# A change to a kernel

A Trainium2 kernel in raw Bass. Each change is traced through the code before it is run; then its result is given, and at the end why.

## The inputs

From the reference program:

~~~python
kernel_name = 'mk_metaformer_d2_conv_nhwc768_r4_4c4161'
~~~

The reference program's inputs, by name, type and shape:

~~~text
x: float32 [8, 16, 16, 192]
L0_conv_qkv_w: float32 [576, 192]
L0_conv_qkv_b: float32 [576]
L0_conv_proj_w: float32 [192, 192]
L0_conv_proj_b: float32 [192]
L0_conv_rel_pos_h: float32 [27, 16]
L0_conv_rel_pos_w: float32 [27, 16]
L0_ffn_in_weight: float32 [768, 192]
L0_ffn_in_bias: float32 [768]
L0_ffn_out_weight: float32 [768, 192]
L1_conv_w1: complex64 [4, 48, 48]
L1_conv_b1: complex64 [4, 48]
L1_conv_w2: complex64 [4, 48, 48]
L1_conv_b2: complex64 [4, 48]
L1_conv_Wb: float32 [192, 192]
L1_conv_bb: float32 [192]
L1_ffn_gate_w: float32 [8, 192]
L1_ffn_w1: float32 [8, 192, 768]
L1_ffn_b1: float32 [8, 768]
L1_ffn_w2: float32 [8, 768, 192]
L1_ffn_b2: float32 [8, 192]
~~~

## The kernel

This version passes the check below. Parts that the changes do not touch are left out, as marked.

~~~python
from contextlib import ExitStack
import concourse.bass as bass
from concourse import mybir
F32 = mybir.dt.float32
BF16 = mybir.dt.bfloat16
I32 = mybir.dt.int32
ALU = mybir.AluOpType
ACT = mybir.ActivationFunctionType
X = mybir.AxisListType.X
ds = bass.ds
P = 128
NIMG = 8
SIDE = 16
TOK = SIDE * SIDE
NTOK = NIMG * TOK
NT = NTOK // P
D = 192
C = 96
WS = 14
WIN = WS * WS
NH = 12
HD = 16
NPAIR = NH // 2
MAINC = WS * SIDE
EDGE = TOK - WIN
PAD0 = P
PAD1 = WIN - PAD0
KBLK = TOK + PAD1
KCOLS = PAD0 + NIMG * KBLK
HALF = 64
KROWS = HALF + 48
AUG = 48
BLK = 48
CPLX = HALF + BLK
HID = 768
HT = HID // P
FREQ = SIDE * (SIDE // 2 + 1)
FT = FREQ // 2
NE = 8
NTILE = 39
CAP = NTOK + P
FREE = NE * CAP
GROUPS = NT // 4
# ... lines 44 to 53 left out
MAX_BANKS = (0, 1, 7)
SCORE_BANKS = (2, 3, 4)
LINKS = 31
EARLY = 9
# ... lines 58 to 65 left out
def metaformer(nc, a, out):
    with ExitStack() as ctx:
        def sb(name, shape, dt=F32, stack=ctx):
            return stack.enter_context(nc.sbuf_tensor(name, shape, dt))
        def sem(name):
            return ctx.enter_context(nc.semaphore(name))
        def dram(name, shape, dt=F32):
            return nc.dram_tensor(name, shape, dt, kind="Internal").ap()
        ps = ctx.enter_context(nc.psum_tensor("ps", [P, 8, 512], F32))
        q_d = [dram(f"q_d{k}", (D, NTOK), dt) for k, dt in enumerate((F32, BF16))]
        k_d = [dram(f"k_d{k}", (D, KCOLS), dt) for k, dt in enumerate((F32, BF16))]
        rel_d = [[dram(f"rel{r}_d{k}", (NH * WS, NTOK), dt) for r in "hw"] for k, dt in enumerate((F32, BF16))]
        o_d = dram("o_d", (D, NTOK))
        xs_d = dram("xs_d", (FREE + P, DX))
        x = sb("x", [P, NT, D])
        ident = sb("ident", [P, P])
        stat = sb("stat", [P, NT, 6])
        mv = sb("mv", [P, NT, 2])
        rstd = sb("rstd", [P, NT])
# ... lines 85 to 89 left out
        qa = sb("qa", [KROWS, 2, NTOK], stack=att)
        qb = sb("qb", [KROWS, 2, NTOK], BF16, stack=att)
        ka = sb("ka", [KROWS, 2, KCOLS], stack=att)
        kb = sb("kb", [KROWS, 2, KCOLS], BF16, stack=att)
        negm = sb("negm", [P, 2, 32], stack=att)
        nege = sb("nege", [P, 2, 8], stack=att)
        mrow = sb("mrow", [16, 2, WIN], stack=att)
        erow = sb("erow", [8, 2, P], stack=att)
        pre = ExitStack()
        qt = sb("qt", [P, 2, NTOK], stack=pre)
        lowq = sb("lowq", [P, 2, NTOK], BF16, stack=pre)
# ... lines 101 to 106 left out
        rel8 = sb("rel8", [P, 2, WS, 8 * WS], stack=pre)
        rel4 = sb("rel4", [P, 2, WS, 4 * WS], stack=pre)
        rels = sb("rels", [8 * WS, 2, NTOK], stack=pre)
        xt1 = sb("xt1", [P, NIMG, 2, KBLK], stack=pre)
# ... lines 111 to 113 left out
        pt = sb("pt", [98, 8, 2 * WIN], stack=att)
# ... lines 115 to 120 left out
        def memory(offset, end):
            pos = [offset]
            def place(name, shape, dt=F32):
                t = nc.alloc_sbuf_tensor_at(name, shape, dt, offset=pos[0])
                size = 4
                for n in shape[1:]:
# ... lines 127 to 148 left out
        idft = up("idft", [FT, 2, 2, TOK])
# ... lines 150 to 152 left out
        xnp = up("xnp", [P, 4, 4, HALF])
# ... lines 154 to 171 left out
        places = down("places", [P, NT])
# ... lines 173 to 189 left out
        add_wait = down("add_wait_i", [P, 40], I32)
        wrow = down("wrow", [P, 2])
        rows3 = down("rows3", [P, 4, DX])
        carry4 = down("carry4", [1, 1])
        xtm = down("xtm", [C, 2, 512])
        xst = down("xst", [P, 2, 2, P])
# ... lines 196 to 204 stand in the diff
                 "n_stat n_aggr n_var n_sd n_inv g_n g_t g_xt g_ps gchain g_exp g_both g_col g_rank g_run g_slot g_tab sc0 sc1 "
                 "tchain free_in res_out0 res_out1 "
                 "xs_in0 xs_in1 xs_in2 xs_in3 e_t e_xt e_wc e_h e_g e_y e_yb e_place e_wd e_w e_ys added0 added1")
        s = {n: sem(n) for n in names.split()}
        from_one = ("o_ok t_exp pv o_out res t4 f_ps "
                    "a_x a_y2 a_out e_ys").split()
        block = ctx.enter_context(nc.Block())
        def rel_done(eng, r):
            eng.wait_ge(s[("relh_ok", "relw_ok")[r % 2]], (8, 5, 16, 11)[r])
        def keys_stored(eng):
# ... lines 215 to 220 stand in the diff
        def rel_copies(eng, copy, r):
            kind = r % 2
            out_ = rels[:, kind, :].rearrange("p (b t) -> p b t", b=NIMG)
            for j in range(4):
                eng.wait_ge(s["rel_ps"], 4 * r + j + 1)
                bank = ps[0:8 * WS, REL_BANKS[r][j], :]
                if kind == 0:
# ... lines 228 to 233 left out
                else:
                    cols = bank.rearrange("p (r b h) -> p r b h", r=4, b=NIMG)
                    full = out_[:, :, 0:MAINC].rearrange("p b (h w) -> p w b h", w=WS)
                    if j < 3:
                        copy(full[:, 4 * j:4 * j + 4], cols, "relw_ok")
                    else:
                        copy(full[:, 12:14], cols[:, 0:2], "relw_ok")
                        copy(out_[:, :, MAINC:].rearrange("p b (h w) -> p w b h", w=2), cols[:, 2:4], "relw_ok")
        def last_rel_copies(eng, copy, r):
            kind = r % 2
            eng.wait_ge(s[f"rel_out{kind}"], 32)
            for j in range(4):
                jj, g = j // 2, j % 2
                out_ = rels[0:4 * WS, kind, g * NTOK // 2:(g + 1) * NTOK // 2].rearrange("p (b t) -> p b t", b=4)
                eng.wait_ge(s["rel_ps"], 4 * r + j + 1)
                bank = ps[0:4 * WS, REL_BANKS[r][j], :]
                if kind == 0:
# ... lines 251 to 254 left out
                    copy(out_[:, :, MAINC + 16 * jj:MAINC + 16 * (jj + 1)].rearrange("p b (r w) -> p r b w", r=8),
                         rows[:, :, n:HALF].rearrange("p r (b w) -> p r b w", b=4), "relh_ok")
                else:
                    cols = bank.rearrange("p (r b h) -> p r b h", r=8, b=4)
                    full = out_[:, :, 0:MAINC].rearrange("p b (h w) -> p w b h", w=WS)
                    if jj == 0:
                        copy(full[:, 0:8], cols, "relw_ok")
                    else:
                        copy(full[:, 8:14], cols[:, 0:6], "relw_ok")
                        copy(out_[:, :, MAINC:].rearrange("p b (h w) -> p w b h", w=2), cols[:, 6:8], "relw_ok")
        def key_cols(b):
            return PAD0 + b * KBLK
        def head(e):
            return slice(e * HALF, e * HALF + AUG)
        def gate_bank(group):
            return 6 if group == GROUPS - 1 else 0
        def rank_bank(group):
            return 7 if group == GROUPS - 1 else 5
        @block.sync
        def _(sp):
            for name in from_one:
                sp.sem_inc(s[name], 1)
# ... lines 277 to 291 stand in the diff
                sp.dma_start(k_d[low][P:D, 0:PAD0], pad[0:HALF, 1, :]).then_inc(s["kp_out"], 16)
            for i in range(NIMG):
                u = i % 2
                cols = slice(PAD0 + i * KBLK, PAD0 + (i + 1) * KBLK)
                sp.wait_ge(s["k1_low"], 2 * i + 2)
                for low, src in enumerate((kst, lowk)):
                    sp.dma_start(k_d[low][0:P, cols], src[:, u, 0, :]).then_inc(s[f"k1_out{u}"], 16)
                    sp.dma_start(k_d[low][P:D, cols], src[last_heads(i, True), u, 1, :]).then_inc(s[f"k1_out{u}"], 16)
            sp.dma_start(xs_d[FREE:, :], a["free_rows"]).then_inc(s["free_in"], 16)
            def store_rels(r):
                kind, rows = r % 2, (slice(0, 8 * WS), slice(8 * WS, 12 * WS))[r // 2]
                n = rows.stop - rows.start
                rel_done(sp, r)
                sp.dma_start(rel_d[0][kind][rows, :], rels[0:n, kind, :]).then_inc(s[f"rel_out{kind}"], 16)
                sp.wait_ge(s[f"low_ok{r}"], 1)
                sp.dma_start(rel_d[1][kind][rows, :], lowr[0:n, kind, :]).then_inc(s[f"rel_out{kind}"], 16)
            def load_pair(p, n, low, queries_keys=True, positions=True):
                Q, K = (qb, kb) if low else (qa, ka)
                for e in range(2):
                    r = e * HALF
                    sq = s[("lb" if low else "lf") + str(n)]
                    if queries_keys:
                        sp.dma_start(Q[r:r + HD, n, :], q_d[low][ds(HD * e + 2 * HD * p, HD), :]).then_inc(sq, 16)
                        sp.dma_start(K[r:r + HD, n, :], k_d[low][ds(HD * e + 2 * HD * p, HD), :]).then_inc(sq, 16)
                    if positions:
                        for kind in range(2):
                            sp.dma_start(Q[r + HD + WS * kind:r + HD + WS * (kind + 1), n, :],
                                         rel_d[low][kind][ds(WS * e + 2 * WS * p, WS), :]).then_inc(sq, 16)
            def max_rows(p, n):
                sp.wait_ge(s["m_row_ok"], 2 * p + 2)
                for e in range(2):
                    r = e * HALF + AUG - 1
                    row = qa[r:r + 1, n, :].rearrange("o (b t) -> o b t", b=NIMG)[:, :, 0:WIN]
                    sp.dma_start(row, mrow[8 * e:8 * e + 8, n, :]).then_inc(s["m_in"], 16)
                    row = qa[r:r + 1, n, :].rearrange("o (bp par t) -> o bp par t", bp=NIMG // 2, par=2)
                    sp.dma_start(row[:, :, :, WIN:],
# ... lines 328 to 336 stand in the diff
                    first = e * HALF + HD + WS * kind
                    sp.dma_start(qb[first:first + WS, 0, :], lowr[WS * e:WS * e + WS, kind, :]
                                 ).then_inc(s["lb0"], 16)
            store_rels(0)
# ... lines 341 to 348 stand in the diff
            load_pair(1, 1, 0)
            load_pair(2, 0, 1)
            for k in range(2):
                sp.wait_ge(s[f"rel_out{k}"], 64)
            def store_outputs(p, to_dram):
                sp.wait_ge(s["o_ok"], 1 + 2 * p + 2)
                for par in range(2):
                    for e in range(2):
                        r = HALF * par + 32 * e
                        src = ot[r:r + HD, :, :].rearrange("p k t -> p (k t)").rearrange("p (bp t) -> p bp t", bp=4)
                        if to_dram:
                            dst = o_d[HD * e + 2 * HD * p:HD * e + 2 * HD * p + HD, :]
                        else:
                            first = HD * e + 2 * HD * p - C
                            dst = ao[first:first + HD, 1, :]
                        dst = dst.rearrange("p (bp t) -> p bp t", bp=4)
                        sp.dma_start(dst[:, :, TOK * par:TOK * par + TOK], src).then_inc(s["o_out"], 16)
            for p in range(NPAIR - 1):
                n = p % 2
                if p > 0:
                    sp.wait_ge(s["t_ps"], 20 * p)
                    load_pair(p + 1, 1 - n, 0)
                    store_outputs(p - 1, True)
                max_rows(p + 1, 1 - n)
                if p + 3 < NPAIR:
                    sp.wait_ge(s["m_ps"], 20 * (p + 1) + 20)
                    load_pair(p + 3, 1 - n, 1)
# ... lines 376 to 379 left out
            for k in range(2):
                sp.wait_ge(s["o_ok"], 1 + 2 * (NPAIR - 1) + k + 1)
                for par in range(2):
                    for e in range(2):
                        r = HALF * par + 32 * e
                        rows = slice(C - 2 * HD + HD * e, C - HD + HD * e)
                        dst = ao[rows, 1, 4 * TOK * k:4 * TOK * (k + 1)].rearrange("p (q par t) -> p q par t", q=2, par=2)
# ... lines 387 to 394 left out
            sp.dma_start(ab2[:], a["ab2"].broadcast_to([FT, 4 * C])).then_inc(s["moe_in"], 16)
# ... lines 396 to 398 left out
            sp.dma_start(b2e[:].rearrange("p e d -> p (e d)"), a["b2e"].broadcast_to([P, NE * D])).then_inc(s["w3_in"], 16)
            for e in range(NE):
                sp.dma_start(xs_d[e * CAP:(e + 1) * CAP, :].rearrange("(t p) d -> p t d", p=P),
                             a["free_rows"].unsqueeze(1).broadcast_to([P, CAP // P, DX])).then_inc(s["free_in"], 16)
            sp.dma_start(out[NT], a["free_rows"][:, 0:D]).then_inc(s["res_out0"], 16)
            def store_residual(group):
                sp.wait_ge(s["res"], 1 + NT + 2 * group + 2)
# ... lines 406 to 409 left out
            def load_rows(j, b, first=None):
                if first is None:
                    first = first_slot_of(j)
                sp.dma_start(xs[:, b, :], xs_d[ds(first, P), :]).then_inc(s[f"xs_in{b}"], 16)
# ... lines 414 to 416 left out
            sp.wait_ge(s["sc0"], 16 * NT)
# ... lines 418 to 425 left out
            first = first_slot_of(EARLY)
            sp.wait_ge(s["sc1"], 16 * NT)
            sp.wait_ge(s["e_ys"], 1 + EARLY - XB + 1)
            load_rows(EARLY, EARLY % XB, first)
# ... lines 430 to 439 left out
                load_rows(j, j % XB)
        @block.gpsimd
        def _(pool):
            done = [0]
            def alone(ins):
                ins.then_inc(s["zero_ok"], 1)
# ... lines 446 to 477 stand in the diff
                        vp[0:rows, nbuf, lo:hi, :, 0:HD],
                        v_all[0:rows, lo:hi, ds(p * 32, 32)].rearrange("p k (e d) -> p k e d", e=2),
                        bv[0:rows, ds(p * 32, 32)].rearrange("p (e d) -> p e d", e=2).unsqueeze(1).broadcast_to(
                            [rows, hi - lo, 2, HD]), ALU.add
                    ).then_inc(s["v_pair"], 1)
                    pool.wait_ge(s["v_pair"], p * 2 + (1 if lo == 0 else 2))
            for r in (2, 3):
                rel_done(pool, r)
                pool.wait_ge(s["lb0"], 128)
# ... lines 487 to 489 left out
            pool.wait_ge(s["v1_ok"], 2 * NIMG)
            values(0, 0)
            values(1, 1)
            lates = [0]
            def late_op(ins):
                ins.then_inc(s["ones_ok"], 1)
# ... lines 496 to 502 stand in the diff
            late_op(nc.gpsimd.memset(xnp[:, :, :, BLK:], 1.0))
            nc.gpsimd.dma_start(wproj[0:C], a["wproj"][0:C]).then_inc(s["w2_in"], 16)
            nc.gpsimd.dma_start(wproj[C:C + 1], a["wproj"][C:C + 1]).then_inc(s["w2_in"], 16)
            for dst, name in ((wb, "wb"), (win, "win"), (wout, "wout"), (dft, "dft"), (idft, "idft"), (ab1, "ab1")):
                nc.gpsimd.dma_start(dst[:], a[name]).then_inc(s["w2_in"], 16)
            nc.gpsimd.dma_start(aw1[:], a["aw1"]).then_inc(s["w2_in"], 16)
            nc.gpsimd.dma_start(aw2[:], a["aw2"]).then_inc(s["w2_in"], 16)
            pool.wait_ge(s["w2_in"], 16 * 10)
            late_op(nc.gpsimd.tensor_scalar(aw1[HALF:P, :, 0:BLK], aw1[HALF:P, :, 0:BLK], -1.0, None, ALU.mult))
            late_op(nc.gpsimd.tensor_scalar(aw2[HALF:CPLX, :, 0:BLK], aw2[HALF:CPLX, :, 0:BLK], -1.0, None, ALU.mult))
# ... lines 513 to 533 left out
            for j in range(NTILE):
# ... lines 535 to 540 left out
                if j >= 3:
                    first = pool.value_load(add_wait[0:1, j:j + 1], min_val=16, max_val=16 * NTILE)
                pool.wait_ge(s["e_ys"], 1 + j + 1)
                if j >= 3:
                    pool.wait_ge(s[f"added{1 - u}"], first)
# ... lines 546 to 558 left out
        def _(act):
            def copy(dst, src, done):
                nc.scalar.activation(dst, src, ACT.Copy).then_inc(s[done], 1)
# ... lines 562 to 568 left out
            def deviation(lo, hi):
                parts[0] += 1
                act.wait_ge(s["var_ok"], parts[0])
                nc.scalar.activation(rstd[:, lo:hi], rstd[:, lo:hi], ACT.Sqrt).then_inc(s["sd_ok"], 1)
            deviation(0, 4)
            def turned_image(i):
                act.wait_ge(s["t1"], i + 1)
                if i == NIMG - 1:
                    act.wait_ge(s["rel_ok"], 4)
                copy(xt1[:, i, :, 0:TOK], ps[:, i % 2, :].rearrange("p (c t) -> p c t", c=2), "xt1_ok")
            def queries(i):
                cols = slice(i * TOK, (i + 1) * TOK)
                rows = last_heads(i)
                act.wait_ge(s["q1_ps"], i + 1)
                nc.scalar.activation(qt[:, 0, cols], ps[:, 2 + 3 * (i % 2), 0:TOK], ACT.Identity, bias=bqk[:, 0:1]
                                     ).then_inc(s["q1_ok"], 1)
                act.wait_ge(s["b1_ps"], i + 1)
                nc.scalar.activation(qt[rows, 1, cols], ps[rows, 3 + 3 * (i % 2), 0:TOK], ACT.Identity,
                                     bias=bqk[rows, 1:2]).then_inc(s["q1_ok"], 1)
                act.wait_ge(s["q1_ok"], 2 * i + 2)
                copy(lowq[:, 0, cols], qt[:, 0, cols], "q1_low")
# ... lines 590 to 600 stand in the diff
                copy(v_all[:, 2 * NIMG + i, :], ps[:, LAST_VALUE_BANK, 0:D], "v1_ok")
                copy(v_all[0:98, 2 * i:2 * i + 2, :], ps[0:98, a_:b_ + 1, 0:D], "v1_ok")
            image_values(0)
            rel_copies(act, copy, 1)
            for i in range(1, 6):
                image_values(i)
            last_rel_copies(act, copy, 3)
            def exps(p, n, more):
                for tu in range(20):
# ... lines 610 to 612 left out
                    if tu < 4:
                        dst, src = pte[:, tu % 2, tu // 2, :], ps[:, SCORE_BANKS[tu % 3], 0:NIMG * EDGE]
                    else:
                        dst, src = pt[:, (tu - 4) % 8, :], ps[0:98, SCORE_BANKS[tu % 3], 0:2 * WIN]
                    nc.scalar.activation(dst, src, ACT.Exp).then_inc(s["t_exp"], 1)
            def turn_max(p, n):
                act.wait_ge(s["m_turned"], p + 1)
                nc.scalar.activation(mrow[:, n, :], ps[0:16, MAX_BANKS[2], 0:WIN], ACT.Copy).then_inc(s["m_row_ok"], 1)
# ... lines 621 to 645 left out
            def spectrum(it, chunks=(0, 1)):
                for c in chunks:
                    for part in range(2):
                        act.wait_ge(s["a_x"], 1 + it * 4 + 2 * c + part + 1)
                        rows = slice(HALF * part, HALF * part + HALF)
                        for e in range(2):
                            copy(xf[rows, 2 * c + e, :], ps[HALF * e:HALF * e + HALF, 2 + 2 * c + part, 0:2 * FREQ], "a_xf")
# ... lines 653 to 679 left out
            deviation(0, NT // 2)
            turned_hidden(0)
            deviation(NT // 2, NT)
# ... lines 683 to 688 left out
            deviation(0, NT - 4)
            deviation(NT - 4, NT)
# ... lines 691 to 727 left out
        def _(dve):
# ... lines 729 to 731 left out
            def normal(dst, t):
                return nc.vector.tensor_scalar(dst, x[:, ds(t, 1), :], mvf[:, ds(t * 2, 1)], rstd[:, ds(t, 1)],
                                               ALU.subtract, ALU.mult)
            parts, aggrs = [0], [0]
            def variances(n, lo, hi, eps):
                dve.wait_ge(s["stat_ok"], NT * (n - 1) + hi)
                for t in range(lo, hi):
                    nc.vector.bn_aggr(mv[:, t, :], stat[:, t, :]).then_inc(s["aggr_ok"], 1)
                aggrs[0] += hi - lo
                dve.wait_ge(s["aggr_ok"], aggrs[0])
                nc.vector.tensor_scalar(rstd[:, lo:hi], mv[:, lo:hi, 1], eps, None, ALU.add).then_inc(s["var_ok"], 1)
            def inv_std(lo, hi):
                parts[0] += 1
                dve.wait_ge(s["sd_ok"], parts[0])
                nc.vector.reciprocal(rstd[:, lo:hi], rstd[:, lo:hi]).then_inc(s["rstd_ok"], 1)
                dve.wait_ge(s["rstd_ok"], parts[0])
            nc.vector.memset(spare[:], 1.0).then_inc(s["spare_ok"], 1)
            def first_stats(j):
# ... lines 750 to 755 stand in the diff
            def normal_image(u, t):
                for k in range(2):
                    normal(xn1[:, u, k:k + 1, :], t + k).then_inc(s["n1"], 1)
            normal_image(0, 0)
# ... lines 760 to 765 stand in the diff
                nc.vector.tensor_copy(kpad[:, q, :], bias.broadcast_to([P, PAD0])).then_inc(s["pad_ok"], 1)
                nc.vector.tensor_copy(lowp[:, q, :], bias.broadcast_to([P, PAD0])).then_inc(s["pad_ok"], 1)
# ... lines 768 to 778 stand in the diff
                if i >= 2:
                    dve.wait_ge(s[f"k1_out{u}"], 64 * (i // 2))
                nc.vector.tensor_scalar(kst[:, u, 0, 0:TOK], ps[:, 4 + 3 * u, 0:TOK], bqk[:, 2:3], HD ** -0.5,
                                        ALU.add, ALU.mult).then_inc(s["k1_ok"], 1)
                dve.wait_ge(s["b1_ps"], i + 1)
                nc.vector.tensor_scalar(kst[rows, u, 1, 0:TOK], ps[rows, 3 + 3 * u, 0:TOK], bqk[rows, 3:4], HD ** -0.5,
                                        ALU.add, ALU.mult).then_inc(s["k1_ok"], 1)
                dve.wait_ge(s["k1_ok"], 2 * i + 2)
                nc.vector.tensor_copy(lowk[:, u, 0, 0:TOK], kst[:, u, 0, 0:TOK]).then_inc(s["k1_low"], 1)
                nc.vector.tensor_copy(lowk[rows, u, 1, 0:TOK], kst[rows, u, 1, 0:TOK]).then_inc(s["k1_low"], 1)
            for i in range(NIMG):
                if i + 2 < NIMG:
# ... lines 791 to 796 stand in the diff
            for r in range(2):
                rel_done(dve, r)
                copy(lowr[:, r, :], rels[:, r, :], f"low_ok{r}")
            def maxima(p, n, mu):
                dve.wait_ge(s["m_ps"], 20 * p + mu + 1)
                if mu < 16:
                    e, b = mu % 2, mu // 2
                    dst = negm[0:98, n, 8 * e + b:8 * e + b + 17:16]
                    src = ps[0:98, MAX_BANKS[mu % 3], 0:2 * WIN].rearrange("p (q k) -> p q k", q=2)
                else:
                    e, hb = mu % 2, (mu - 16) // 2
                    dst = nege[:, n, 4 * e + 2 * hb:4 * e + 2 * hb + 2]
                    src = ps[:, MAX_BANKS[mu % 3], :].rearrange("p (q k) -> p q k", q=2)
                nc.vector.tensor_reduce(dst, src, X, ALU.max, negate=True).then_inc(s["m_red"], 1)
            def by_block(t):
                return t.rearrange("p (b c) -> p b c", c=32)
            def sums_out(p, k, step):
# ... lines 814 to 820 left out
                elif step == 2:
                    dve.wait_ge(s["o_rec"], done + 1)
                    nc.vector.tensor_tensor(by_block(onr[:])[:, :, 0:HD], by_block(ott[:])[:, :, 0:HD],
                                            rinv[:].unsqueeze(2).broadcast_to([P, 16, HD]), ALU.mult
# ... lines 825 to 830 left out
            def pair(p, n):
                first = p == 0
                for mu in range(MAX_AHEAD, 20):
                    step = mu - MAX_AHEAD - INVERT_AT
                    if 0 <= step < 4 and not first:
# ... lines 836 to 873 left out
            def block_normals(n):
                for k in range(4):
                    t = n * 4 + k
                    nc.vector.tensor_scalar(xnp[:, k, :, 0:BLK], x[:, t, :].rearrange("p (n d) -> p n d", n=4),
                                            mvf[:, 2 * t:2 * t + 1], rstd[:, t:t + 1], ALU.subtract, ALU.mult
# ... lines 879 to 884 left out
            variances(2, 0, NT // 2, 1e-5)
            projected(range(4, 6))
            inv_std(0, NT // 2)
            normals(0)
            projected(range(6, 8))
            variances(2, NT // 2, NT, 1e-5)
            inv_std(NT // 2, NT)
# ... lines 892 to 895 left out
            with dve.Fori(0, GROUPS - 1) as it:
                dve.wait_ge(s["t4"], 1 + it + 1)
                normals(it + 1)
                residual("f_ps", NT // 2, it)
            variances(3, 0, NT - 4, 1e-6)
            inv_std(0, NT - 4)
            block_normals(0)
            residual("f_ps", NT // 2, GROUPS - 1)
            variances(3, NT - 4, NT, 1e-6)
            inv_std(NT - 4, NT)
# ... lines 906 to 916 left out
            def per8(v):
                return v.unsqueeze(2).broadcast_to([P, 4, NE])
# ... lines 919 to 922 left out
            def mixed(it):
                for k in range(2):
                    dve.wait_ge(s["a_out"], 1 + it * 2 + k + 1)
                    onto_residual(it * 4 + 2 * k, 6 + k, NT + it * 2 + k, 2 * k)
# ... lines 927 to 932 left out
            def token_rows(group):
# ... lines 934 to 936 left out
                for k in range(4):
                    nc.vector.tensor_scalar(rows[group][:, k:k + 1, 0:D], x[:, ds(group * 4 + k, 1), :], mv4[:, k, 0:1],
                                            rstd4[:, k:k + 1], ALU.subtract, ALU.mult).then_inc(s["g_n"], 1)
# ... lines 940 to 946 left out
            def chosen(group, it=None):
# ... lines 948 to 950 left out
                link(group, tt(g["prob"][:], g["exp"][:], per8(v4["rsum"][:]), ALU.mult))
                def pick(p_, m, k_, one):
                    link(group, red(v4[m][:], g[p_][:], X, ALU.max))
                    link(group, tt(g["eq"][:], g[p_][:], per8(v4[m][:]), ALU.is_equal))
                    link(group, tt(g["t"][:], g["eq"][:], rev[:], ALU.mult))
# ... lines 956 to 960 left out
                link(group, nc.vector.scalar_tensor_tensor(g["rest"][:], g["one1"][:], -2.0, g["prob"][:],
                                                           ALU.mult, ALU.add))
                pick("rest", "m2", "k2", "one2")
                tt(g["both"][:], g["one1"][:], g["one2"][:], ALU.add).then_inc(s["g_both"], 1)
            def shares(group):
# ... lines 966 to 968 left out
                link(group, tt(v4["w1"][:], v4["m1"][:], v4["rden"][:], ALU.mult))
                link(group, tt(v4["w2"][:], v4["m2"][:], v4["rden"][:], ALU.mult))
# ... lines 971 to 973 left out
            def slots(group):
# ... lines 975 to 977 left out
                link(group, nc.vector.tensor_tensor_scan(flat(g["cum"]), scan0[:].rearrange("p e t -> p (e t)"),
                                                         flat(g["tot"]), 0.0, ALU.mult, ALU.add))
                link(group, tt(flat(g["t"]), flat(g["cum"]), flat(g["tot"]), ALU.subtract))
                link(group, tt(g["slot"][:], by_expert(g["t"]).rearrange("p e t -> p t e"),
                               v8["next"][:].unsqueeze(1).broadcast_to([P, 4, NE]), ALU.add))
                link(group, tt(g["slot"][:], g["slot"][:],
                               ps[:, rank_bank(group), 0:4 * NE].rearrange("p (t e) -> p t e", e=NE), ALU.add))
                for k, one in enumerate(("one1", "one2")):
                    link(group, tt(g["t"][:], g["slot"][:], g[one][:], ALU.mult))
# ... lines 987 to 1058 left out
            def result(j, b, u, adds, e=None):
# ... lines 1060 to 1067 left out
                nc.vector.scalar_tensor_tensor(wrow[:, 0:1], xs[:, b, D + 3:D + 4], tile["rev"][:, ds(j, 1)],
                                               xs[:, b, D + 2:D + 3], ALU.is_equal, ALU.mult).then_inc(s["e_wd"], 1)
# ... lines 1070 to 1072 left out
                nc.vector.tensor_scalar(ys[:, u, :], yb[:], wrow[:, 1:2], None, ALU.mult).then_inc(s["e_ys"], 1)
# ... lines 1074 to 1144 left out
        def _(pe):
# ... lines 1146 to 1150 left out
            def turn_image(i):
                pe.wait_ge(s["n1"], 2 * i + 2)
                if i >= 2:
                    pe.wait_ge(s["xt1_ok"], i - 1)
# ... lines 1155 to 1158 left out
                last.then_inc(s["t1"], 1)
            def halves(q):
                return slice(HALF * q, HALF * q + HALF)
            def project_image(i):
                pe.wait_ge(s["xt1_ok"], i + 1)
                if i >= 2:
                    pe.wait_ge(s["q1_ok"], 2 * (i - 1))
                    pe.wait_ge(s["k1_ok"], 2 * (i - 1))
                bank = 2 + 3 * (i % 2)
                part = HALF * (i >= NIMG // 2)
                xt_ = xt1[:, i, :, 0:TOK]
                queries, both, keys = (ps[:, bank + m, 0:TOK] for m in range(3))
# ... lines 1171 to 1173 left out
                mm(queries, wqkv[halves(0), HALF_QK:HALF_QK + P], xt_[halves(0), 0], start=False, stop=True
                   ).then_inc(s["q1_ps"], 1)
                mm(keys, wqkv[halves(1), HALF_QK:HALF_QK + P], xt_[halves(1), 1], start=False, stop=True
                   ).then_inc(s["k1_ps"], 1)
                mm(both, wqkv[halves(0), HALF_B + part:HALF_B + part + P], xt_[halves(0), 0], start=False, stop=True
                   ).then_inc(s["b1_ps"], 1)
            def image_values(i):
                if i >= 2:
                    pe.wait_ge(s["v1_ok"], 2 * (i - 1))
                banks = VALUE_BANKS[i % 2]
                out_ = [ps[0:98, banks[q], 0:D] for q in range(2)] + [ps[:, LAST_VALUE_BANK, 0:D]]
                cols = [slice(98 * q, 98 * q + 98) for q in range(2)] + [slice(WIN, KBLK)]
                for m, q in enumerate((0, 1, 0)):
                    if m == 2:
                        pe.wait_ge(s["v1_ok"], 2 * i)
                    mm(out_[m], xt1[:, i, 1 - q, cols[m]], wqkv[:, WV + q * D:WV + (q + 1) * D], start=True, stop=False)
                for m, q in enumerate((0, 1, 0)):
                    last = mm(out_[m], xt1[halves(q), i, q, cols[m]], wqkv[halves(q), WV + 2 * D:WV + 3 * D],
                              start=False, stop=True)
                last.then_inc(s["v1_ps"], 1)
# ... lines 1194 to 1201 left out
            pe.wait_ge(s["q1_ok"], 2 * (NIMG - 1))
            pe.wait_ge(s["k1_ok"], 2 * (NIMG - 1))
            image_values(0)
            def relative(r):
                kind = r % 2
                qi = qt[:, 0, :].rearrange("p (b t) -> p b t", b=NIMG)
                for j in range(4):
                    if (r, j) == (0, 3):
                        pe.wait_ge(s["v1_ok"], 2)
                    for q in range(4):
                        i = 4 * j + q
                        table = rel8[:, kind, i % WS, :]
                        dst = ps[0:8 * WS, REL_BANKS[r][j], q * P:(q + 1) * P]
                        if kind == 0:
# ... lines 1216 to 1220 left out
                        else:
                            last = mm(dst, table, qi[:, :, MAINC + i - WS:TOK:2], start=True, stop=True)
                    last.then_inc(s["rel_ps"], 1)
            def last_relative(r):
                kind = r % 2
                for jj in range(2):
                    for q in range(8):
                        i = 8 * jj + q
                        for g in range(2):
                            table = rel4[halves(g), kind, i % WS, :]
                            qi = qt[halves(g), 1, g * NTOK // 2:(g + 1) * NTOK // 2].rearrange("p (b t) -> p b t", b=4)
                            dst = ps[0:4 * WS, REL_BANKS[r][2 * jj + g], q * HALF:(q + 1) * HALF]
                            if kind == 0:
                                mm(dst[:, 0:4 * WS], table, qi[:, :, WS * i:WS * i + WS], start=True, stop=True)
                                last = mm(dst[:, 4 * WS:HALF], table, qi[:, :, MAINC + 2 * i:MAINC + 2 * i + 2],
# ... lines 1236 to 1238 left out
                            else:
                                last = mm(dst, table, qi[:, :, MAINC + i - WS:TOK:2], start=True, stop=True)
                            if q == 7:
                                last.then_inc(s["rel_ps"], 1)
            pe.wait_ge(s["rel_ok"], 4)
            pe.wait_ge(s["q1_ok"], 2 * NIMG)
            pe.wait_ge(s["k1_ok"], 2 * NIMG)
# ... lines 1246 to 1251 left out
            def max_unit(p, n, mu):
# ... lines 1253 to 1259 left out
                if mu < 16:
                    e, b = mu % 2, mu // 2
                    for q in range(2):
                        last = mm(ps[0:98, bank, q * WIN:(q + 1) * WIN],
                                  qb[head(e), n, b * TOK + 98 * q:b * TOK + 98 * q + 98],
                                  kb[head(e), n, key_cols(b):key_cols(b) + WIN], start=True, stop=True)
                else:
                    e, hb = mu % 2, (mu - 16) // 2
                    for k in range(4):
                        b = 4 * hb + k
                        par, q = b % 2, k // 2
                        r = slice(HALF * par, HALF * par + HALF)
                        lhs = qb[head(e), n, b * TOK + TOK - HALF:b * TOK + TOK]
                        mm(ps[r, bank, q * 256:q * 256 + P], lhs, kb[head(e), n, 0:P], start=True, stop=True)
                        last = mm(ps[r, bank, q * 256 + P:q * 256 + 256], lhs,
                                  kb[head(e), n, key_cols(b) + WIN:key_cols(b) + KBLK], start=True, stop=True)
# ... lines 1276 to 1283 left out
            def score_units(p, n, j):
                pe.wait_ge(s["t_exp"], 1 + 20 * p + (2 * j - 1 if j else 0))
                banks = [SCORE_BANKS[(2 * j + e) % 3] for e in range(2)]
                if j == 0:
                    for e in range(2):
                        mm(ps[:, banks[e], 0:NIMG * EDGE], ka[head(e), n, 0:PAD0],
                           qa[head(e), n, :].rearrange("p (b t) -> p b t", b=NIMG)[:, :, WIN:], start=True, stop=True
                           ).then_inc(s["t_ps"], 1)
                elif j == 1:
                    for b in range(NIMG):
                        for e in range(2):
                            last = mm(ps[:, banks[e], b * EDGE:(b + 1) * EDGE],
                                      ka[head(e), n, key_cols(b) + WIN:key_cols(b) + KBLK],
                                      qa[head(e), n, b * TOK + WIN:(b + 1) * TOK], start=True, stop=True)
                            if b == NIMG - 1:
                                last.then_inc(s["t_ps"], 1)
                else:
                    b = j - 2
                    for k in range(2):
                        for e in range(2):
                            last = mm(ps[0:98, banks[e], k * WIN:(k + 1) * WIN],
                                      ka[head(e), n, key_cols(b) + 98 * k:key_cols(b) + 98 * k + 98],
                                      qa[head(e), n, b * TOK:b * TOK + WIN], start=True, stop=True)
                            if k == 1:
                                last.then_inc(s["t_ps"], 1)
            def product(p, n, w):
                pe.wait_ge(s["t_exp"], 1 + 20 * p + 4 * w + 4)
                if w == 0:
                    def edge(k, par):
                        return ps[:, 5 + k, :].rearrange("p (q t) -> p q t", q=2)[:, :, WIN:]
                    for k in range(2):
                        for par in range(2):
                            for e in range(2):
                                r = HALF * par + 32 * e
# ... lines 1318 to 1320 left out
                        for q in range(2):
                            for par in range(2):
                                for e in range(2):
                                    r = HALF * par + 32 * e
# ... lines 1325 to 1327 left out
                else:
                    for kt in range(2):
                        for par in range(2):
                            for e in range(2):
                                b = 2 * w - 2 + par
                                k, q = b // 4, b % 4 // 2
                                r = HALF * par + 32 * e
                                last = mm(ps[r:r + 32, 5 + k, q * TOK:q * TOK + WIN], vp[0:98, n, 2 * b + kt, e, :],
                                          pt[:, (2 * b + e) % 8, kt * WIN:(kt + 1) * WIN], start=(kt == 0), stop=(kt == 1))
                last.then_inc(s["pv"], 1)
            def pair(p, n):
                first = p == 0
                for j in range(10):
# ... lines 1341 to 1348 left out
                    if j == 0:
                        if not first:
# ... lines 1351 to 1353 left out
                    score_units(p, n, j)
                    for mu in mus[2:]:
                        max_unit(whose, buf, mu)
                    if j in PRODUCT_AT:
                        if PRODUCT_AT[j] == 0:
                            pe.wait_ge(s["o_tr"], 2 * p)
# ... lines 1360 to 1366 stand in the diff
                if mu in VALUES_AT:
                    image_values(VALUES_AT[mu])
                if mu in LAST_REL_AT:
                    r = LAST_REL_AT[mu]
                    if r == 2:
                        pe.wait_ge(s["v1_ok"], 12)
                    else:
                        rel_done(pe, 2)
                    last_relative(r)
            max_turn(0, 0)
            rel_done(pe, 3)
# ... lines 1378 to 1383 stand in the diff
                pair(p, p % 2)
            product(NPAIR - 1, 1, 4)
            def project(i, bank):
                for k in range(2):
                    last = two(ps[:, bank, k * D:(k + 1) * D], lambda c: ao[:, c, ds(i * TOK + k * P, P)],
                               lambda c: wproj[:, c, :])
# ... lines 1390 to 1409 left out
            def turn_hidden(src):
                for c in range(2):
                    for k in range(4):
                        last = nc.tensor.transpose(ps[:, c, k * P:(k + 1) * P], src[:, k, 64 * c:64 * c + P], ident[:])
                last.then_inc(s["t4"], 1)
            def hidden_layer(it):
                pe.wait_ge(s["xt4_ok"], it * 2 + 2)
                for i in range(HT // 2):
# ... lines 1418 to 1423 left out
                    for q in range(2):
                        half = (HT + i) * P
                        r = slice(64 * q, 64 * q + 64)
                        last = mm(ps[:, banks[q], :], win[r, half:half + P], xh[r, q, :], start=False, stop=True)
                    last.then_inc(s["h_ps"], 1)
                pe.wait_ge(s["res"], 1 + NT // 2 + it * 2)
# ... lines 1430 to 1439 left out
            pe.wait_ge(s["res"], 1 + NT // 2)
# ... lines 1441 to 1472 left out
            def second_layer(it):
                pe.wait_ge(s["xt4_ok"], 2 * GROUPS + it * 2 + 2)
                pe.wait_ge(s["res"], 1 + NT + it * 2)
# ... lines 1476 to 1478 left out
                for k in range(4):
                    i, f = k // 2, k % 2
                    first = i * FREQ + f * FT
                    for n in range(4):
                        last = mm(ps[0:FT, 2 + k, n * C:(n + 1) * C], y1[:, n, first:first + FT], aw2[:, n, :],
# ... lines 1484 to 1558 left out
            def first(j, u, gelus):
# ... lines 1560 to 1568 left out
                for m in range(HT):
                    r = slice(64 * (m % 2), 64 * (m % 2) + 64)
# ... lines 1571 to 1606 left out
def constants():
    import numpy as np
    order = window_order()
    h, w = order // SIDE, order % SIDE
    win = (w >= WS) * 1 + (h >= WS) * 2
    kconst = np.zeros((32, KCOLS), np.float32)
    def put(col, kh, kw, pens):
        kconst[kh, col] = 1
# ... lines 1615 to 1617 left out
        kconst[31, col] = 1
# ... lines 1619 to 1630 left out
    qconst = np.zeros((4, NIMG, TOK), np.float32)
    for i in range(3):
        qconst[i][:, win == i + 1] = BIG
    qconst = qconst.reshape(4, NTOK)
# ... lines 1635 to 1673 left out
def packed(w, b):
    import numpy as np
    cols = w.reshape(D, HT, P)
# ... lines 1677 to 1690 left out
def layout(v):
    import numpy as np
    order = window_order()
# ... lines 1694 to 1707 left out
    own = np.arange(P)[:, None] // HD
    own = np.concatenate([own == np.arange(8), own % 4 == np.arange(4)], 1).astype(np.float32)
    arr["rel"] = np.stack([np.concatenate([np.tile(np.concatenate(ts, 1), (8, 1)), own], 1) for ts in tabs], 1)
# ... lines 1711 to 1713 left out
    for n in range(4):
        first = HALF * (n % 2)
# ... lines 1716 to 1724 left out
    for n in range(4):
        for part in range(2):
            first = HALF * part
# ... lines 1728 to 1752 left out
~~~

## The check

Each version is built for the chip and then run in the instruction-level simulator with its race detector on. The run must end, and the outputs must be finite and agree with the reference within bounds. A version can fail by a data race, a semaphore race, a deadlock, NaN or inf, wrong values, a read of memory that it has not written, or a refusal by the build. The simulator fills memory that was never written with NaN and refuses most reads of bytes that still belong to an earlier tile.

## Change 1, to the kernel above

~~~diff
--- before.py
+++ after.py
@@ -196,9 +196,9 @@
         rows = [over_xh("rows0", [P, 4, DX])] + [ht_end(f"rows{k}", [P, 4, DX]) for k in (1, 2)] + [rows3]
         names = ("spare_ok x_in0 x_in1 x_in2 x_in3 ident_in b_in bv_in rel_in rel_ok w1_in wv_in w2_in w3_in "
                  "stat_ok aggr_ok var_ok sd_ok rstd_ok ones_ok zero_ok "
-                 "n1 t1 xt1_ok q1_ps k1_ps b1_ps v1_ps q1_ok k1_ok v1_ok k1_out0 k1_out1 q1_out kp_out "
+                 "n1 t1 xt1_ok q1_ps k1_ps b1_ps v1_ps q1_ok k1_ok v1_ok k1_out0 k1_out1 q1_out q_low_out kp_out "
                  "rel_ps relh_ok relw_ok rel_out0 rel_out1 low_ok0 low_ok1 low_ok2 low_ok3 k1_low q1_low bks_ok pad_ok "
-                 "const_in lb0 lb1 lf0 lf1 v_pair "
+                 "const_in const_late lb0 lb1 lf0 lf1 v_pair "
                  "m_ps m_red m_turned m_row_ok m_in t_ps t_exp pv o_zero o_tr o_rec o_nrm o_ok o_out o_last0 o_last1 "
                  "ao_in p_ps res n4 t4 xt4_ok h_ps h_ok f_ps "
                  "a_x a_xf a_p1 a_y1 a_p2 a_y2 a_out moe_in xz "
@@ -215,6 +215,14 @@
             for k in range(2):
                 eng.wait_ge(s[f"k1_out{k}"], 64 * (NIMG // 2))
             eng.wait_ge(s["kp_out"], 64)
+        def spread(eng, kind):
+            for tables, n, first in ((rel8, 8, WIN), (rel4, 4, WIN + 8)):
+                shape = [P, WS, n, WS]
+                entries = xt1[:, NIMG - 1, kind, 0:WIN].rearrange("p (i k) -> p i k", i=WS)
+                own = xt1[:, NIMG - 1, kind, first:first + n]
+                eng.tensor_tensor(tables[:, kind].rearrange("p i (n k) -> p i n k", n=n),
+                                  entries.unsqueeze(2).broadcast_to(shape),
+                                  own.unsqueeze(1).unsqueeze(3).broadcast_to(shape), ALU.mult).then_inc(s["rel_ok"], 1)
         def last_heads(i, keys=False):
             first = HALF * ((i >= NIMG // 2) != keys)
             return slice(first, first + HALF)
@@ -277,15 +285,18 @@
             def tokens(j):
                 sp.dma_start(x[:, 4 * j:4 * j + 4, :], a["xp"].rearrange("t p d -> p t d")[:, 4 * j:4 * j + 4, :]
                              ).then_inc(s[f"x_in{j}"], 16)
+            sp.dma_start(xt1[:, NIMG - 1, :, 0:WIN + 12], a["rel"]).then_inc(s["rel_in"], 16)
             tokens(0)
             sp.dma_start(ident[:], a["ident"]).then_inc(s["ident_in"], 16)
             sp.dma_start(wqkv[:, 0:WV], a["wqkv"][:, 0:WV]).then_inc(s["w1_in"], 16)
             sp.dma_start(bqk[:, 0:4], a["bqk"]).then_inc(s["b_in"], 16)
-            sp.dma_start(xt1[:, NIMG - 1, :, 0:WIN + 12], a["rel"]).then_inc(s["rel_in"], 16)
             for j in range(1, 4):
                 tokens(j)
             sp.dma_start(wqkv[:, WV:], a["wqkv"][:, WV:]).then_inc(s["wv_in"], 16)
             sp.dma_start(bv[:], a["bv"].broadcast_to([P, D])).then_inc(s["bv_in"], 16)
+            for e in range(2):
+                sp.dma_start(qb[e * HALF + 44:e * HALF + 48, 0, :], a["qconst_low"].bitcast(BF16)).then_inc(s["const_in"], 16)
+                sp.dma_start(kb[e * HALF + 16:e * HALF + 48, 0, :], a["kconst_low"].bitcast(BF16)).then_inc(s["const_in"], 16)
             sp.wait_ge(s["pad_ok"], 8)
             for low, pad in enumerate((kpad, lowp)):
                 sp.dma_start(k_d[low][0:P, 0:PAD0], pad[:, 0, :]).then_inc(s["kp_out"], 16)
@@ -328,9 +339,8 @@
                                  erow[4 * e:4 * e + 4, n, :].rearrange("p (par t) -> p par t", par=2)[:, :, 4:]
                                  ).then_inc(s["m_in"], 16)
             keys_stored(sp)
-            sp.wait_ge(s["q1_out"], 16 * 2 * NIMG)
+            sp.wait_ge(s["q_low_out"], 16 * NIMG)
             load_pair(0, 0, 1, positions=False)
-            load_pair(0, 0, 0, positions=False)
             for kind in range(2):
                 sp.wait_ge(s[f"low_ok{kind}"], 1)
                 for e in range(2):
@@ -341,8 +351,9 @@
             store_rels(1)
             for k in range(2):
                 sp.wait_ge(s[f"rel_out{k}"], 32)
+            sp.wait_ge(s["q1_out"], 48)
+            load_pair(0, 0, 0)
             load_pair(1, 1, 1)
-            load_pair(0, 0, 0, queries_keys=False)
             max_rows(0, 0)
             store_rels(2)
             store_rels(3)
@@ -446,32 +457,29 @@
                 done[0] += 1
                 pool.wait_ge(s["zero_ok"], done[0])
             alone(nc.gpsimd.memset(xt1[:, :, :, TOK:], 0.0))
+            pool.wait_ge(s["rel_in"], 16)
+            spread(nc.gpsimd, 1)
+            pool.wait_ge(s["rstd_ok"], 2)
             alone(nc.gpsimd.memset(v_all[:, 3 * NIMG, :], 0.0))
             alone(nc.gpsimd.memset(vp[:, :, :, :, HD:], 1.0))
-            pool.wait_ge(s["rel_in"], 16)
-            for kind in range(2):
-                for tables, n, first in ((rel8, 8, WIN), (rel4, 4, WIN + 8)):
-                    shape = [P, WS, n, WS]
-                    entries = xt1[:, NIMG - 1, kind, 0:WIN].rearrange("p (i k) -> p i k", i=WS)
-                    own = xt1[:, NIMG - 1, kind, first:first + n]
-                    nc.gpsimd.tensor_tensor(tables[:, kind].rearrange("p i (n k) -> p i n k", n=n),
-                                            entries.unsqueeze(2).broadcast_to(shape),
-                                            own.unsqueeze(1).unsqueeze(3).broadcast_to(shape), ALU.mult
-                                            ).then_inc(s["rel_ok"], 1)
-            for n in range(2):
-                for e in range(2):
-                    nc.gpsimd.dma_start(qa[e * HALF + 44:e * HALF + 48, n, :], a["qconst"]).then_inc(s["const_in"], 16)
-                    nc.gpsimd.dma_start(ka[e * HALF + 16:e * HALF + 48, n, :], a["kconst"]).then_inc(s["const_in"], 16)
-                    nc.gpsimd.dma_start(qb[e * HALF + 44:e * HALF + 48, n, :], a["qconst_low"].bitcast(BF16)
-                                        ).then_inc(s["const_in"], 16)
-                    nc.gpsimd.dma_start(kb[e * HALF + 16:e * HALF + 48, n, :], a["kconst_low"].bitcast(BF16)
-                                        ).then_inc(s["const_in"], 16)
             for i in range(0, NIMG, 2):
                 cols = slice(i * TOK, (i + 2) * TOK)
                 pool.wait_ge(s["q1_low"], 2 * i + 4)
-                for low, src in enumerate((qt, lowq)):
-                    nc.gpsimd.dma_start(q_d[low][0:P, cols], src[:, 0, cols]).then_inc(s["q1_out"], 16)
-                    nc.gpsimd.dma_start(q_d[low][P:D, cols], src[last_heads(i), 1, cols]).then_inc(s["q1_out"], 16)
+                nc.gpsimd.dma_start(q_d[1][0:P, cols], lowq[:, 0, cols]).then_inc(s["q_low_out"], 16)
+                nc.gpsimd.dma_start(q_d[1][P:D, cols], lowq[last_heads(i), 1, cols]).then_inc(s["q_low_out"], 16)
+            nc.gpsimd.dma_start(q_d[0][0:P, :], qt[:, 0, :]).then_inc(s["q1_out"], 16)
+            for i in (0, NIMG // 2):
+                cols = slice(i * TOK, (i + NIMG // 2) * TOK)
+                nc.gpsimd.dma_start(q_d[0][P:D, cols], qt[last_heads(i), 1, cols]).then_inc(s["q1_out"], 16)
+            for n in range(2):
+                for e in range(2):
+                    nc.gpsimd.dma_start(qa[e * HALF + 44:e * HALF + 48, n, :], a["qconst"]).then_inc(s["const_late"], 16)
+                    nc.gpsimd.dma_start(ka[e * HALF + 16:e * HALF + 48, n, :], a["kconst"]).then_inc(s["const_late"], 16)
+                    if n == 0:
+                        nc.gpsimd.dma_start(qb[e * HALF + 44:e * HALF + 48, 1, :], a["qconst_low"].bitcast(BF16)
+                                            ).then_inc(s["const_late"], 16)
+                        nc.gpsimd.dma_start(kb[e * HALF + 16:e * HALF + 48, 1, :], a["kconst_low"].bitcast(BF16)
+                                            ).then_inc(s["const_late"], 16)
             def values(p, nbuf):
                 for lo, hi, rows in ((0, 2 * NIMG, 98), (2 * NIMG, 3 * NIMG + 1, P)):
                     nc.gpsimd.tensor_tensor(
@@ -496,7 +504,8 @@
                 lates[0] += 1
                 pool.wait_ge(s["ones_ok"], lates[0])
             keys_stored(pool)
-            pool.wait_ge(s["q1_out"], 16 * 2 * NIMG)
+            pool.wait_ge(s["q_low_out"], 16 * NIMG)
+            pool.wait_ge(s["q1_out"], 48)
             for k in range(2):
                 pool.wait_ge(s[f"rel_out{k}"], 64)
             late_op(nc.gpsimd.memset(ao[C:C + 1, :, :], 1.0))
@@ -590,11 +599,13 @@
                 copy(lowq[rows, 1, cols], qt[rows, 1, cols], "q1_low")
             act.wait_ge(s["b_in"], 16)
             turned_image(0)
-            deviation(4, NT)
+            deviation(4, 8)
             for i in range(NIMG):
                 if i + 1 < NIMG:
                     turned_image(i + 1)
                 queries(i)
+                if i == 0:
+                    deviation(8, NT)
             def image_values(i):
                 a_, b_ = VALUE_BANKS[i % 2]
                 act.wait_ge(s["v1_ps"], i + 1)
@@ -750,6 +761,8 @@
                 dve.wait_ge(s[f"x_in{j}"], 16)
                 for t in range(4 * j, 4 * j + 4):
                     stats(t)
+            dve.wait_ge(s["rel_in"], 16)
+            spread(nc.vector, 0)
             first_stats(0)
             variances(1, 0, 4, 1e-6)
             inv_std(0, 4)
@@ -760,6 +773,8 @@
             dve.wait_ge(s["b_in"], 16)
             nc.vector.tensor_scalar(bqk[:, 4:6], bqk[:, 2:4], HD ** -0.5, None, ALU.mult).then_inc(s["bks_ok"], 1)
             normal_image(1, 2)
+            first_stats(1)
+            variances(1, 4, 8, 1e-6)
             dve.wait_ge(s["bks_ok"], 1)
             for q in range(2):
                 bias = bqk[:, 4 + q:5 + q]
@@ -768,11 +783,8 @@
                 for dst in (kst, lowk):
                     nc.vector.tensor_copy(dst[:, :, q, TOK:], bias.unsqueeze(2).broadcast_to([P, 2, PAD1])
                                           ).then_inc(s["pad_ok"], 1)
+            inv_std(4, 8)
             dve.wait_ge(s["pad_ok"], 8)
-            for j in range(1, 4):
-                first_stats(j)
-            variances(1, 4, NT, 1e-6)
-            inv_std(4, NT)
             def keys(i, u):
                 rows = last_heads(i, True)
                 dve.wait_ge(s["k1_ps"], i + 1)
@@ -791,6 +803,11 @@
                     dve.wait_ge(s["t1"], i + 1)
                     normal_image(i % 2, 2 * i + 4)
                 keys(i, i % 2)
+                if i == 0:
+                    for j in range(2, 4):
+                        first_stats(j)
+                    variances(1, 8, NT, 1e-6)
+                    inv_std(8, NT)
             def copy(dst, src, done):
                 nc.vector.tensor_copy(dst, src).then_inc(s[done], 1)
             rel_copies(dve, copy, 0)
@@ -1360,7 +1377,7 @@
                             pe.wait_ge(s["v_pair"], 2 * p + 2)
                         product(p, n, PRODUCT_AT[j])
             rel_done(pe, 0)
-            pe.wait_ge(s["const_in"], 16 * 16)
+            pe.wait_ge(s["const_in"], 64)
             pe.wait_ge(s["lb0"], 128)
             for mu in range(20):
                 max_unit(0, 0, mu)
@@ -1378,6 +1395,7 @@
             for i in (6, 7):
                 image_values(i)
             pe.wait_ge(s["lb1"], 128)
+            pe.wait_ge(s["const_late"], 192)
             for mu in range(MAX_AHEAD):
                 max_unit(1, 1, mu)
             for p in range(NPAIR):
~~~

### Trace

1. Diff, hunk by hunk.
- Names: adds semaphores `q_low_out` and `const_late`.
- `spread`: the `rel8`/`rel4` fill for one `kind`, read from `xt1[:, 7, kind]`, with `rel_ok` +2 per call.
- sync start: the `rel` load goes first; four constant loads into `qb`/`kb` buffer 0 move here from gpsimd (`const_in`).
- sync middle: `q_low_out` 128 gates the low pair load; `load_pair(0, 0, 0)` comes later, after `q1_out` 48.
- gpsimd start: `spread(nc.gpsimd, 1)`, a wait on `rstd_ok` 2, low query stores, three full-precision stores, and twelve constant loads on `const_late`, four into `qa`, four into `ka`, two each into `qb` and `kb` buffer 1.
- gpsimd late: waits `q_low_out` 128 and `q1_out` 48.
- scalar: the deviation ranges become (4, 8) and (8, 16).
- vector: `spread(nc.vector, 0)`; statistics split into tiles 4–7 and 8–15.
- tensor: `const_in` 64 before pair 0's maxima; `const_late` 192 before `max_unit(1, 1, mu)`.

2. Is `rel_ok` still sound with two producers? gpsimd adds 2 and vector adds 2. The tensor engine waits for 4, and `turned_image(7)`, which overwrites `xt1[:, 7, :, 0:TOK]`, also waits for 4. Only all four increments reach 4, so mixed producers cannot satisfy it early. Both producers wait `rel_in` 16, which is the single load. It covers columns 0–207 per kind; entries use 0–195, `own` uses 196–203 and 204–207. The gpsimd memset covers `TOK:` (from 256), disjoint from the load. All operands are SBUF and start at partition 0, so they are legal on both engines. The question closes at `act.wait_ge(s["rel_ok"], 4)`.

3. Can the split statistics deadlock? Vector order: `variances(1, 0, 4)`, `inv_std(0, 4)`, `normal_image(1, 2)`, `variances(1, 4, 8)` (waits `stat_ok` 8), `inv_std(4, 8)` (waits `sd_ok` 2). Scalar issues `deviation(4, 8)` after `turned_image(0)`, which needs `t1` 1, hence `n1` 2 from `normal_image(0, 0)`, already issued. In the key loop at i = 0, `normal_image(0, 4)` uses `rstd[4:6]`, ready after `rstd_ok` 2. `keys(0)` then needs `k1_ps` 1 and `b1_ps` 1. The third `variances` gives `var_ok` 3, and `inv_std(8, NT)` waits `sd_ok` 3. Scalar reaches `deviation(8, NT)` after `turned_image(1)` (`n1` 4) and `queries(0)`; `project_image(0)` needs only `xt1_ok` 1. No cycle appears in the printed waits. i = 1 uses tiles 6, 7; i = 2 uses 8, 9, after `inv_std(8, NT)`; i = 5 uses 14, 15. The `parts` counters agree on both engines at 1, 2, 3.

4. Does gpsimd's `rstd_ok` 2 wait close a cycle? It needs `inv_std(4, 8)`, whose chain in step 3 uses none of gpsimd's later work in printed lines. The tensor prologue (1194–1201) is left out, so a `zero_ok` wait there is not visible.

5. Are query counts right? Low stores: i = 0, 2, 4, 6, two each, 8 × 16 = 128 = `16 * NIMG`. Last trip waits `q1_low` 2·6+4 = 16, all images. The full stores follow it and read `qt` for all images: one for rows 0–127, then `last_heads(0)` = partitions 0–63 and `last_heads(4)` = 64–127; 3 × 16 = 48. Each wait takes the full total, so partial completions cannot meet it. `load_pair(0, 0, 0)` reads `q_d[0]` after 48 and `rel_d[0]` after `rel_out0`/`rel_out1` reach 32.

6. Are buffer 0's low constants ready? Two heads × two loads = 4 × 16 = 64, matching `pe.wait_ge(s["const_in"], 64)`. Rows are `qb` 44–47 and `kb` 16–47 plus head offsets. `load_pair(0, 0, 1, positions=False)` writes rows 0–15 and the position loads 16–43 of `qb`, so they are disjoint. Both sides are BF16, so no cast is asked of the sync queue. Buffer 1's low constants are in `const_late`: 2 × 2 × 2 + 2 × 2 = 12, × 16 = 192, waited before `max_unit(1, 1, ...)`. This closes.

7. Who else touches the `qa` constant rows? The gpsimd load writes `qa[e * HALF + 44:e * HALF + 48, n, :]`, partitions 44–47 and 108–111. `max_rows` sets `r = e * HALF + AUG - 1` = 47 and 111, and loads `mrow` into `qa[r:r + 1, n, :]`. So partitions 47 and 111 are written by both: the constant load puts the last row of `qconst` there, which is zero (only rows 0–2 are set to `BIG`), and the maximum must land afterwards.

8. What orders the two writes for p = 0, n = 0? Before the change, the tensor engine's `const_in` 256 preceded pair 0's maxima, so `m_row_ok` implied that `qa`'s constants had landed. Now those loads count on `const_late`, whose only printed wait is after `max_turn(0, 0)`, `image_values(6)`, `image_values(7)` and `lb1` 128. `max_rows(0, 0)` on sync waits only `m_row_ok` 2. That follows `turn_max(0, 0)`, gated by `m_turned` 1 from `max_turn(0, 0)`, ahead of the `const_late` wait.

9. Could another path order them? The sync queue's earlier waits are `q_low_out` 128, `low_ok*`, `rel_out*` 32 and `q1_out` 48. The `q1_out` stores are issued by gpsimd before the constant loads, so their completion says nothing about later loads. The scalar and tensor steps leading to `m_row_ok` 2 need `const_in`, `lb0` and the maxima reductions; none waits on `const_late`. Even issue before `max_rows` would not be completion: the Trainium skill's DMA page states that the ordering a kernel author has is the completion semaphore, whose full increment shows that the data has landed. The suspicion stands: a write-after-write on `qa` partitions 47 and 111, buffer 0. If the constants land second, the maximum is erased to zero.

10. Is buffer 1 affected? `max_rows(1, 1)` waits `m_row_ok` 4, after pair 1's maxima, which begin after `const_late` 192. That pair is ordered. Score reads of `qa` and `ka` also follow that wait. Only buffer 0's first maximum rows are exposed.

11. Weighing: counts, statistics, and table fill close on printed lines. The missing order between the `qa[..., 0, :]` constant loads and `max_rows(0, 0)` holds on every schedule, since no printed chain of waits links them, and a race detector should meet it at that store. Wrong values would need an unlucky landing order, so they rank second. The forecast is a data race.

Verdict before the run: it fails with a data race (chance of passing: 8 in 100).

### Result

The version failed with a data race.

~~~text
RaceCondition: Single-core race (core 0)
WRITE(qa) without proper synchronization with prior op WRITE(qa) that updates const_late to 16, but this WRITE only waited on const_late >= 0. Both are SDMA packets (numbered per (queue, engine) ring, over the whole run, in the order their producers registered them): prior is packets on SWDGE queue 0 (qPoolDynamic) engines 0,1,2,3 (#11 on engine 0); current is packets on HWDGE queue of SP (qSPDynamicHW) engines 0,1,2,3,4,5,6,7 (#79 on engine 0): different DMA queues, and nothing but a waited semaphore orders packets across queues. Remedy: wait the earlier DMA's semaphore before issuing the lat [cut]
Prior Instruction I-812 :  PL DMACopy out=[dt.float32@qa_set+180224:[[4096, 4], [1, 2048]]] in=[dt.float32@in_qconst_set:[[2048, 4], [1, 2048]]] queue=qPoolDynamic mode=Copy oob_is_err=True cce_op=AluOpType.bypass single_packet=False ant_dge_precooked=False  update:S[const_late]+=16
Current Instruction I-261 :  SP DMACopy wait:S[m_row_ok]>=2 out=[dt.float32@qa_set+192512:[[4096, 1], [256, 8], [1, 196]]] in=[dt.float32@mrow_set:[[392, 8], [1, 1], [1, 196]]] queue=qSPDynamicHW mode=Copy oob_is_err=True cce_op=AluOpType.bypass single_packet=False ant_dge_precooked=False  update:S[m_in]+=16
~~~

## Trying a fix

Steps 7 to 9 found it. Prior `I-812` starts at 180224 = 44 × 4096, current `I-261` at 192512 = 47 × 4096: partition 47, in `max_rows(0, 0)`, unordered after `const_late`. The sync queue needs the full 192; one wait there covers partition 111 too.

~~~diff
--- before.py
+++ after.py
@@ -355,4 +355,5 @@
             load_pair(0, 0, 0)
             load_pair(1, 1, 1)
+            sp.wait_ge(s["const_late"], 192)
             max_rows(0, 0)
             store_rels(2)
~~~

Waiting for all twelve completions orders both `qa` constant rows before `max_rows(0, 0)`, and every later maximum row follows in the same queue. The printed gpsimd waits before those loads, `rel_in`, `rstd_ok` and `q1_low`, need no later sync work, so no deadlock appears. The tensor engine's own wait stays for its reads. The remaining risk is a second fault in omitted lines that this early race hid. Chance of passing: 87 in 100.

The patched version passed the check.

The run confirms that this order clears the race, ends without deadlock and agrees with the reference; the patched version was not run on a chip. The patch cures the fault. The wait also covers the `ka`, `qb` and buffer 1 loads, so sync can no longer overlap them with `max_rows(0, 0)`. The forecast's gpsimd list leaves out `pool.wait_ge(s["zero_ok"], done[0])`, which needs only the engine's own memsets. No other printed place needs mending.

## Why change 1 failed

The rule is in the message and in the Trainium skill's DMA page: a waited completion orders two DMA writes to the same bytes; sharing the engines does not. Before the change, the tensor engine's `const_in` 256 stood before pair 0's maxima, so `m_row_ok` 2 implied the constants.

A chip can be harmed: if the constants land last, the zero row replaces the maxima, which `kconst[31, col] = 1` feeds into the scores. That outcome was not run.

The trace in hindsight. The forecast was right, by the right cause; steps 7 to 9 decided it. Step 9 is false in one place, harmlessly: "The sync queue's earlier waits are `q_low_out` 128, `low_ok*`, `rel_out*` 32 and `q1_out` 48" omits `pad_ok` 8, `k1_low`, `k1_out0`/`k1_out1` 256, `kp_out` 64 and the `rel_done` waits; none covers the constants. The counts 128, 48, 64 and 192 recount. Step 4 left open a `zero_ok` wait in lines left out; the patched version's pass, with the same gpsimd order, shows no such deadlock. No second fault showed.

To carry over. When loads move from one completion semaphore to a later one, list every later writer of the same rows, not just the readers, and check that each still waits, directly or through a chain, on the new semaphore's full count.
